# A change to a kernel

A Trainium2 kernel in Tile. Each change is traced through the code before it is run; then its result is given, and at the end why.

## The inputs

From the reference program:

~~~python
kernel_name = 'mk_flamingo_gated_d2_seqx_r4_202b23'
~~~

The reference program's inputs, by name, type and shape:

~~~text
x: float32 [16, 256, 256]
ctx_1024: float32 [16, 77, 256]
fside_BxSxS2_0: float32 [16, 256, 77]
mask_BxSxS2_ik1: int32 [16, 256, 77]
g_xattn: float32 [2]
g_ffn: float32 [2]
L0_xattn_ln1_g: float32 [256]
L0_xattn_ln1_b: float32 [256]
L0_xattn_ln2_g: float32 [256]
L0_xattn_ln2_b: float32 [256]
L0_xattn_Wq: float32 [256, 1024]
L0_xattn_Wkv: float32 [256, 2048]
L0_xattn_Wo: float32 [1024, 256]
L0_ffn_router_w: float32 [8, 256]
L0_ffn_expert_weights: float32 [8, 256, 256]
L1_xattn_wq_k: float32 [256, 256]
L1_xattn_wq_b: float32 [256]
L1_xattn_wk_k: float32 [256, 256]
L1_xattn_wk_b: float32 [256]
L1_xattn_wv_k: float32 [256, 256]
L1_xattn_wv_b: float32 [256]
L1_xattn_wo_k: float32 [256, 256]
L1_xattn_wo_b: float32 [256]
L1_ffn_Wq: float32 [256, 512]
L1_ffn_Wk: float32 [256, 512]
L1_ffn_Wv: float32 [256, 512]
L1_ffn_Wqa: float32 [256, 64]
L1_ffn_Wqb: float32 [64, 512]
L1_ffn_Wka: float32 [256, 64]
L1_ffn_Wkb: float32 [64, 512]
L1_ffn_Wg1a: float32 [256, 16]
L1_ffn_Wg1b: float32 [16, 512]
L1_ffn_bg1: float32 [512]
L1_ffn_Wg2a: float32 [256, 16]
L1_ffn_Wg2b: float32 [16, 512]
L1_ffn_bg2: float32 [512]
L1_ffn_We: float32 [256, 4]
L1_ffn_Wga: float32 [256, 64]
L1_ffn_Wgb: float32 [64, 512]
L1_ffn_norm_w: float32 [64]
L1_ffn_Wo: float32 [512, 256]
~~~

## The kernel

This version passes the check below. Parts that the changes do not touch are left out, as marked.

~~~python
from contextlib import ExitStack
import numpy as np
import concourse.bass as bass
import concourse.tile as tile
from concourse import mybir
from concourse._compat import with_exitstack
from concourse.masks import make_identity
F32 = mybir.dt.float32
I32 = mybir.dt.int32
AF = mybir.ActivationFunctionType
ALU = mybir.AluOpType
AX = mybir.AxisListType
PSUM = bass.MemoryType.PSUM
P = 128
B, S, D = 16, 256, 256
# ... lines 16 to 26 left out
    def __init__(self, tc, engine, tied=True):
        self.tc, self.engine, self.tied = tc, engine, tied
# ... lines 29 to 33 left out
def flamingo_kernel(tc: tile.TileContext, t, out):
    nc = tc.nc
    with tc.tile_pool(name="flag", bufs=1) as fp:
        check = {n: fp.tile(shape, F32, tag=n, name=n) for n, shape in (
            ("esum", [P, 2 * S]), ("rsum", [P, S]), ("most", [P, 2 * B]), ("uneven", [P, B]),
            ("gates", [P, 2 * B]), ("second", [P, 16]), ("logs", [P, 2 * B]),
# ... lines 40 to 48 left out
def layers(ctx: ExitStack, tc: tile.TileContext, t, out, check):
# ... lines 50 to 63 left out
    def load_w(name, rows, cols, pool=cp):
        w = pool.tile([P, rows // P, cols], F32, tag=name, name=name)
        src = t[name].rearrange("(k p) f -> p k f", p=P)
        step = min(rows // P, max(1, (1 << 20) // (P * cols * 4)))
        for k in range(0, rows // P, step):
            nc.sync.dma_start(out=w[:, k:k + step, :], in_=src[:, k:k + step, :])
# ... lines 70 to 112 left out
        before, offs = (ws1.tile(shape, F32, tag=n, name=n) for n, shape in (
            ("before", [P, 5, 32]), ("offs", [P, 2, 2, 8])))
# ... lines 115 to 123 left out
    ident = const("ident", [P, P])
    make_identity(nc, ident)
# ... lines 126 to 139 left out
    def layernorm(dst, src, p, n):
# ... lines 141 to 143 left out
        for i in range(n):
            dve3.bn_stats(bst[:p, i, :], src[:, i, :])
            dve3.bn_aggr(mv[:p, i, :], bst[:p, i, :])
        rsqrt_eps(rstd[:p, :n], mv[:p, :n, 1], 1.0, n, p)
        for i in range(n):
            dve3.tensor_scalar(dst[:, i, :], src[:, i, :], mv[:p, i, 0:1], rstd[:p, i:i + 1],
                                    ALU.subtract, ALU.mult)
    def moments(src, p=P, n=2, by_act=False):
# ... lines 152 to 154 left out
        for i in range(n):
            dve.bn_stats(bst[:p, i, :], src[:, i, :])
# ... lines 157 to 168 left out
    def normed(dst, src, mv, rs, p=P, n=2):
        for i in range(n):
            act.activation(dst[:, i, :], src[:, i, :], AF.Identity, bias=rs[:p, 1, i:i + 1],
# ... lines 172 to 177 left out
    def softmax_last(pool, tag, src, shape):
        a = shape[1]
        mx = st.tile([P, a], F32, tag=tag + "mx", name=tag + "mx")
        dve3.tensor_reduce(mx, src, AX.X, ALU.max)
        e = pool.tile(shape, F32, tag=tag, name=tag)
        dve3.tensor_tensor(e, src, bc(mx, shape, 2), ALU.subtract)
# ... lines 184 to 200 left out
    NK, KC = S + S2, 111
    def stage0():
        with ExitStack() as sx:
# ... lines 204 to 208 left out
            def bank(name):
                return pss.tile([P, 512], F32, tag="ps", name=name)
# ... lines 211 to 218 left out
            def keys_values(b):
                kvT[b] = w2.tile([P, 2, NK], F32, tag="kvT", name="kvT")
                for k in range(2):
                    ps = bank("tr")
                    for i in range(2):
                        nc.tensor.transpose(ps[:, i * P:(i + 1) * P], xn[b][:, i, k * P:(k + 1) * P], ident)
                    nc.tensor.transpose(ps[:, S:NK], cn[b][:, 0, k * P:(k + 1) * P], ident[:S2, :S2])
# ... lines 226 to 269 left out
            def values(b, m, i, p, den):
# ... lines 271 to 273 left out
                for j in range(2):
                    ps = bank("pT")
                    for c in range(3):
                        nc.tensor.transpose(ps[:KC, c * P:(c + 1) * P], p[:, j, c * KC:(c + 1) * KC], ident)
                    src = ps[:KC, :3 * P].rearrange("p (c q) -> p c q", c=3)
                    if j == 0:
                        nc.scalar.copy(pT[:, j], src)
                    else:
                        nc.vector.tensor_copy(pT[:, j], src)
# ... lines 283 to 291 left out
            def project(b):
                for i in range(2):
                    oT = w2.tile([P, 8, P], F32, tag="oT", name="oT")
                    for h in range(2):
                        ps = bank("oT")
                        for m in range(4):
                            nc.tensor.transpose(ps[:, m * P:(m + 1) * P],
                                                o[b][:, i, (4 * h + m) * P:(4 * h + m + 1) * P], ident)
# ... lines 300 to 325 left out
    class Route:
# ... lines 327 to 335 left out
        def norm(self, b):
            self.xn[b] = ws1.tile([P, 2, D], F32, tag=f"rxn{b % 2}", name="rxn")
            normed(self.xn[b], xs[b], *self.mv.pop(b))
        def turn(self, b, bank, portion=None):
# ... lines 340 to 347 left out
            for k in range(2):
                for i in range(2):
                    pe.transpose(ps[:, (2 * k + i) * P:(2 * k + i + 1) * P], xn[:, i, k * P:(k + 1) * P], ident)
            act.copy(xnT, ps.rearrange("p (k s) -> p k s", k=2))
        def logits(self, b, bank):
            ps, xnT = bank("rt"), self.xnT.pop(b)
# ... lines 354 to 362 left out
        def exps(self, b):
            z = self.ps.pop(b)[:, :, :8]
# ... lines 365 to 385 left out
        def weigh(self, b):
            (h1, h2), (m2, den) = self.hs[b], self.m2.pop(b)
# ... lines 388 to 404 left out
        def weighted(self, b):
            if b < 0:
                return []
            w, add, xn = self.e.pop(b), self.add.pop(b), self.xn.pop(b)
# ... lines 409 to 423 left out
        def place(self, b):
            (_, h1, h2), ps, count = self.hs.pop(b), self.ps.pop(b), check["rows"][:, b // 8]
            base = st.tile([P, 2, 2, 8], F32, tag="base", name="base")
            at = st.tile([P, 2, 2, 2, 8], F32, tag="at", name="at")
            row = st.tile([P, 2, 2, 2], F32, tag="row", name="row")
# ... lines 429 to 443 left out
        def next_gather(self):
            if not self.gathers:
                return
            b, i, k = self.gathers.pop(0)
# ... lines 448 to 463 left out
    def stage0_fast():
        with ExitStack() as sx:
# ... lines 466 to 469 left out
                return pairs.tile([P, 2, 512], F32, tag="ps", name=name)
            def bank(name):
                return pair(name)[:, 0, :]
# ... lines 473 to 486 left out
            def normed_y(b):
                y[b] = w1.tile([P, 2, D], F32, tag="y", name="y")
                normed(y[b], xs[b], *mvs.pop((b, "x")))
            def normed_all(b):
                xn[b] = w1.tile([P, 2, D], F32, tag="xn", name="xn")
                normed(xn[b], y.pop(b), *mvs.pop((b, "y")))
                if b in c_new:
                    n = c_count(c_new[b])
                    cn[b] = w1.tile([P, 1, D], F32, tag="cn", name="cn")
                    normed(cn[b][:n], cs[b][:n].unsqueeze(1), *mvs.pop((b, "c")), n, 1)
            def turn(b):
# ... lines 498 to 501 left out
                for k in range(2):
                    ps = both[:, k, :]
                    for i in range(2):
                        pe.transpose(ps[:, i * P:(i + 1) * P], xn[b][:, i, k * P:(k + 1) * P], ident)
                    if n:
                        pe.transpose(ps[:, S:S + n], cn[b][:n, 0, k * P:(k + 1) * P], ident[:n, :n])
# ... lines 508 to 528 left out
            def all_values(b, turns=lambda *a: None, between=()):
# ... lines 530 to 546 left out
                for c in range(2):
# ... lines 548 to 552 left out
                    if between:
                        between.pop(0)()
# ... lines 555 to 569 left out
            def scores(b, g):
                x_qk = qk.pop((b, g))
# ... lines 572 to 639 left out
            def warm(src, n):
                ps = bank("warm")
                for _ in range(n):
                    pe.matmul(ps[:, :D], ones, src, start=True, stop=True)
# ... lines 644 to 714 left out
            return pss.tile([P, 512], F32, tag="ps", name=name)
# ... lines 716 to 722 left out
    def w3_load(name, shape, src=None):
        x = c3(name, shape)
        src = t[src or name]
        weights.append((x, src if len(src.shape) == len(shape) else src.rearrange("(k p) f -> p k f", p=P)))
# ... lines 727 to 735 left out
    def load_weights(n):
        for x, src in weights[:n]:
            nc.sync.dma_start(out=x, in_=src)
# ... lines 739 to 741 left out
    def normed_T(pool, bank, xn):
        xnT = pool.tile([P, 2, S], F32, tag="xnT", name="xnT")
        ps = bank("tr")
        for k in range(2):
            for i in range(2):
                nc.tensor.transpose(ps[:, (2 * k + i) * P:(2 * k + i + 1) * P], xn[:, i, k * P:(k + 1) * P], ident)
        nc.scalar.copy(xnT, ps.rearrange("p (k s) -> p k s", k=2))
        return xnT
    def stage1():
        with ExitStack() as sx:
# ... lines 752 to 754 left out
            def bank(name):
                return pss.tile([P, 512], F32, tag="ps", name=name)
            def route(b):
# ... lines 758 to 760 left out
                ps = bank("rt")
# ... lines 762 to 805 left out
    def stage2():
        with ExitStack() as sx:
# ... lines 808 to 811 left out
            def bank(name):
                return pss.tile([P, 512], F32, tag="ps", name=name)
            def prepare(b):
# ... lines 815 to 825 left out
                for k in range(2):
                    nc.tensor.transpose(ps[:, k * S2:(k + 1) * S2], cs[b][:, k * P:(k + 1) * P], ident[:S2, :S2])
# ... lines 828 to 873 left out
            def values(b, i, pg, den, v):
                pT = w2.tile([S2, 16, P], F32, tag="pT", name="pT")
                for g in range(4):
                    ps = bank("pT")
                    for j in range(4):
                        nc.tensor.transpose(ps[:S2, j * P:(j + 1) * P], pg[:, 4 * g + j, :], ident)
                    src = ps[:S2, :].rearrange("p (j q) -> p j q", j=4)
                    if g == 3:
                        nc.vector.tensor_copy(pT[:, 4 * g:4 * g + 4, :], src)
                    else:
                        nc.scalar.copy(pT[:, 4 * g:4 * g + 4, :], src)
# ... lines 885 to 893 left out
                for k in range(2):
                    nc.tensor.transpose(ps[:, k * P:(k + 1) * P], o[:, k * P:(k + 1) * P], ident)
# ... lines 896 to 915 left out
    def stage1_fast(keep, prep, bank):
        with ExitStack() as sx:
# ... lines 918 to 923 left out
                return psx.tile([P, 512], F32, tag="ps", name=name)
# ... lines 925 to 935 left out
            def mask(b):
                mk = mks.pop(b)
# ... lines 938 to 974 left out
            def turned(u):
                x, _, e, lo, hi = place_of(u)
                ps = own_bank("xT")
                for i in range(lo, hi):
                    for k in range(2):
                        pe.transpose(ps[:, (2 * (i - lo) + k) * P:(2 * (i - lo) + k + 1) * P],
                                     xin[x][:, i, k * P:(k + 1) * P], ident)
# ... lines 982 to 984 left out
            def expert(u):
                x, half, e, lo, hi = place_of(u)
                ps, xt = own_bank("ex"), xT.pop(u)
# ... lines 988 to 997 left out
            last = B - 1
            half = 8 * per
            def weighted():
                for x in route.weighted(last):
                    x()
            weighted = []
            def weigh_rows(n):
                if n == 0:
                    weighted.extend(route.weighted(last))
                weighted[n]()
            steps = {0: [(route.ranks, last - 1, bank)], 1: [(route.place, last - 1), (route.stats, last)],
                     3: [(route.norm, last)], 5: [(route.turn, last, bank)], 6: [(route.logits, last, bank)],
                     7: [(route.exps, last)], 8: [(route.choose, last)], 9: [(route.weigh, last)],
                     10: [(route.ranks, last, bank), (weigh_rows, 0)], 11: [(weigh_rows, 1), (route.place, last)],
# ... lines 1012 to 1015 left out
            for n in range(4):
                steps.setdefault(2 + n, []).append((route.scatter, last - 1, n))
                steps.setdefault(13 + n, []).append((route.scatter, last, n))
# ... lines 1019 to 1044 left out
    class Prepare:
# ... lines 1046 to 1054 left out
        def norm(self, b):
            self.xn[b] = self.pool.tile([P, 2, D], F32, tag="xn", name="xn")
            normed(self.xn[b], xs[b], *self.mv.pop(b))
# ... lines 1058 to 1062 left out
        def turn(self, b):
            x, ps = self.xn.pop(b), self.bank("tr")
            xnT = self.xnT[b] = self.pool.tile([P, 2, S], F32, tag="xnT", name="xnT")
            for k in range(2):
                for i in range(2):
                    pe.transpose(ps[:, (2 * k + i) * P:(2 * k + i + 1) * P], x[:, i, k * P:(k + 1) * P], ident)
            act.copy(xnT, ps.rearrange("p (k s) -> p k s", k=2))
        def queries(self, b):
            xnT, ps = self.xnT.pop(b), self.bank("q")
# ... lines 1072 to 1078 left out
    def stage2_fast(prep, bank, begin):
        with ExitStack() as sx:
# ... lines 1081 to 1091 left out
            def scores(b, c):
# ... lines 1093 to 1101 left out
                if c == 0:
                    gpx[b] = bank("gpx")
                    act.copy(gpx[b][:S2, :S], gps.pop(b))
# ... lines 1105 to 1109 left out
            def values(b, c):
# ... lines 1111 to 1114 left out
                for lo, x in ((0, pgs.pop((b, c))), (S, es.pop((b, c)))):
# ... lines 1116 to 1124 left out
            def outputs(b, c):
                ps, rd = ods.pop((b, c))
# ... lines 1127 to 1130 left out
            def project(b):
                ps, x = bank("proj"), oT.pop(b)
# ... lines 1133 to 1176 left out
    def stage3():
        with ExitStack() as sx:
# ... lines 1179 to 1181 left out
            def bank(name):
                return pss.tile([P, 512], F32, tag="ps", name=name)
            def tokens(i):
                return slice(i * P, (i + 1) * P)
            def prepare(b):
# ... lines 1187 to 1189 left out
                low = w2.tile([P, 2, S], F32, tag="low", name="low")
                for c in range(2):
                    ps = bank("low")
# ... lines 1193 to 1195 left out
                    if c == 0:
                        nc.vector.tensor_copy(low[:, c, :], ps[:, :S])
                    else:
                        nc.vector.tensor_scalar(low[:, c, :], ps[:, :S], vec[:, V_ONE:V_ONE + 1], None, ALU.add)
                ps = bank("rt")
                for i in range(2):
                    for k in range(2):
                        nc.tensor.matmul(ps[:, 4 * i:4 * i + 4], xnT[:, k, tokens(i)], we3[:, k, :],
# ... lines 1204 to 1210 left out
                for i in range(2):
                    nc.tensor.transpose(ps[:4, i * P:(i + 1) * P], hot[:, i, :], ident)
                    nc.tensor.transpose(ps[:4, (2 + i) * P:(3 + i) * P], rw[:, i, :], ident)
# ... lines 1214 to 1216 left out
                for i in range(2):
                    nc.tensor.matmul(same[:, tokens(i)], hT[:, 0, tokens(i)], hT[:, 0, tokens(i)],
# ... lines 1219 to 1232 left out
                for i in range(2):
                    ps = bank("v")
                    for k in range(2):
                        nc.tensor.matmul(ps, xnT[:, k, tokens(i)], wv3[:, k, :], start=k == 0, stop=k == 1)
                    nc.scalar.copy(v[:, i, :], ps)
                    ps = bank("k2")
                    nc.tensor.matmul(ps, low[64:P, 0, tokens(i)], lbk[64:P, :], start=True, stop=True)
# ... lines 1240 to 1251 left out
                    for n, (lo, hi) in enumerate(((64, 81), (96, 113), (0, 64))):
                        ps = bank("z")
                        nc.tensor.matmul(ps, low[lo:hi, 1, tokens(i)], lbg[lo:hi, :], start=True, stop=True)
# ... lines 1255 to 1264 left out
                return b, xnT, low, em, am, v, k2, gk, gw, o
            def factors(m, n, xnT, low, em, k2, gk):
# ... lines 1267 to 1273 left out
                else:
                    for i in range(2):
                        nc.tensor.transpose(kq[:, tokens(i)], k2[:, i, cols], ident)
                    nc.tensor.matmul(kq[:, S:], lbk[:64, cols], low[:64, 0, :], start=True, stop=True)
# ... lines 1278 to 1321 left out
            def finish(b, gw, o):
# ... lines 1323 to 1332 left out
                for i in range(2):
                    ps = bank("oT")
                    for m in range(4):
                        nc.tensor.transpose(ps[:, m * P:(m + 1) * P], o[:, i, m * P:(m + 1) * P], ident)
# ... lines 1337 to 1346 left out
            for u in range(B):
                b, xnT, low, em, am, v, k2, gk, gw, o = ahead
                ready, done = None, []
                for m in range(4):
                    for n in range(2):
                        f = factors(m, n, xnT, low, em, k2, gk)
                        if ready is not None:
                            done.append(products(*ready, am))
                        ready = f
                        if len(done) == 2:
                            values(m - 1, *done, v, o)
                            done = []
                    if m == 0 and ended is not None:
                        finish(*ended)
                    if m == 1 and b + 1 < B:
                        ahead = prepare(b + 1)
                done.append(products(*ready, am))
                values(3, *done, v, o)
                ended = b, gw, o
            finish(*ended)
    def stage3_fast(early_bank):
        with ExitStack() as sx:
            w0 = w1 = sx.enter_context(tc.tile_pool(name="f3w0", bufs=1, side="right", reuse_waits="tile"))
            pss = None
            def of(b):
                return w1 if b % 2 else w0
            def bank(name):
                return pss.tile([P, 512], F32, tag="ps", name=name) if pss else early_bank(name)
            def tokens(i):
                return slice(i * P, (i + 1) * P)
            def matmul(*a, **k):
                tc.keep_in_program_order(nc.tensor.matmul(*a, **k))
            def transpose(*a):
                tc.keep_in_program_order(nc.tensor.transpose(*a))
            halves = w1.tile([P, P], F32, tag="halves", name="halves")
            nc.sync.dma_start(out=halves, in_=t["halves"])
            lbg2 = w1.tile([P, 512], F32, tag="lbg2", name="lbg2")
            nc.sync.dma_start(out=lbg2[:64], in_=t["lbg"][64:P, :])
            nc.sync.dma_start(out=lbg2[64:], in_=t["lbg"][:64, :])
            low2 = w1.tile([64, P], F32, tag="low2", name="low2")
            wo = w1.tile([P, 4, D], F32, tag="wo", name="wo")
            hots = [w1.tile([P, 2, 4], F32, tag=f"hot{n}", name=f"hot{n}") for n in range(2)]
            xn, xnT, low, lg, hT, em, am, lowd = {}, {}, {}, {}, {}, {}, {}, {}
            v, gw, u_, oT = {}, {}, {}, {}
            mvs = {}
            def bias(b):
                pool.tensor_tensor(xs[b], xs[b], bc(gbo, [P, 2, D], 1), ALU.add)
            def stats(b):
                mvs[b] = moments(xs[b])
            def norm(b):
                x = xn[b] = w0.tile([P, 2, D], F32, tag="xn", name="xn")
                mv, rs = mvs.pop(b)
                for i in range(2):
                    dve.tensor_scalar(x[:, i, :], xs[b][:, i, :], mv[:, i, 0:1], rs[:, 0, i:i + 1],
                                      ALU.subtract, ALU.mult)
            def norm_ahead(b):
                xn[b] = w0.tile([P, 2, D], F32, tag="xn", name="xn")
                every = "p i (k d) -> p i k d"
                normed(xn[b].rearrange("p k (i d) -> p i k d", i=2), xs[b].rearrange(every, k=2), *mvs.pop(b))
            def turn(b):
                xnT[b] = of(b).tile([P, 2, S], F32, tag="xnT", name="xnT")
                ps = bank("tr")
                for k in range(2):
                    for i in range(2):
                        transpose(ps[:, (2 * k + i) * P:(2 * k + i + 1) * P], xn[b][:, i, k * P:(k + 1) * P], ident)
                act3.copy(xnT[b], ps.rearrange("p (k s) -> p k s", k=2))
            def turn_ahead(b):
                xnT[b] = of(b).tile([P, 2, S], F32, tag="xnT", name="xnT")
                y = w1.tile([P, 4, P], F32, tag="turned", name="turned")
                dve3.transpose(y.rearrange("p x d -> p (x d)"), xn[b].rearrange("p k d -> p (k d)"))
                to = xnT[b].rearrange("p k (i s) -> p (k i) s", i=2)
                for q in range(0, P, 32):
                    for r in range(0, P, 32):
                        nc.sync.dma_start(out=to[r:r + 32, :, q:q + 32], in_=y[q:q + 32, :, r:r + 32])
            def lows(b):
                low[b] = of(b).tile([P, 2, S], F32, tag="low", name="low")
                ps = bank("low")
                for c in range(2):
                    for k in range(2):
                        matmul(ps[:, c * S:(c + 1) * S], la[:, k, c * P:(c + 1) * P], xnT[b][:, k, :],
                                         start=k == 0, stop=k == 1)
                dve3.tensor_copy(low[b][:, 0, :], ps[:, :S])
                dve3.tensor_scalar(low[b][:, 1, :], ps[:, S:], vec[:, V_ONE:V_ONE + 1], None, ALU.add)
                lowd[b] = of(b).tile([P, S], F32, tag="lowd", name="lowd")
                nc.sync.dma_start(out=lowd[b][64:], in_=low[b][:64, 1, :])
                if b > 0:
                    for r in range(0, 64, 32):
# ... lines 1434 to 1449 stand in the diff
                dve.reciprocal(den, den)
            def route(b):
                e, shape = e_.pop(b), [P, 2, 4]
                dve.tensor_tensor(e, e, bc(den_.pop(b), shape, 2), ALU.mult)
                m, q, c = (st.tile(x, F32, tag=n, name=n) for n, x in (("em", [P, 2]), ("eq", shape), ("ec", [P, 2])))
                dve.tensor_reduce(m, e, AX.X, ALU.max)
                first = bc(prio[:, 4:], shape, 1)
                dve.tensor_tensor(q, e, bc(m, shape, 2), ALU.is_equal)
                dve.tensor_tensor(q, q, first, ALU.mult)
                dve.tensor_reduce(c, q, AX.X, ALU.max)
                dve.tensor_tensor(q, q, bc(c, shape, 2), ALU.is_equal)
                dve.tensor_tensor(hots[b % 2], q, e, ALU.mult)
            def gates(b, i):
                if i == 0:
                    lg[b] = of(b).tile([P, 2, 2, 512], F32, tag="lg", name="lg")
                for n, (lo, hi) in enumerate(((64, 81), (96, 113))):
                    ps = bank("z")
                    matmul(ps, low[b][lo:hi, 1, tokens(i)], lbg[lo:hi, :], start=True, stop=True)
                    act3.activation(lg[b][:, i, n, :], ps, AF.Exp, scale=-1.0)
            def all_gates(b):
                lg[b] = of(b).tile([P, 2, 2, 512], F32, tag="lg", name="lg")
                two = psa.tile([P, 2, 512], F32, tag="sc", name="sc")
                one = [bank("z"), bank("z")]
                for i in range(2):
                    for n, (lo, hi) in enumerate(((0, 17), (32, 49))):
                        x, w = (low2[lo:hi, :], lbg2[lo:hi, :]) if i else (low[b][64 + lo:64 + hi, 1, tokens(0)],
                                                                         lbg[64 + lo:64 + hi, :])
                        matmul(two[:, n, :] if i else one[n], x, w, start=True, stop=True)
                act3.activation(lg[b][:, 0, 0, :], one[0], AF.Exp, scale=-1.0)
                act3.activation(lg[b][:, 1], two, AF.Exp, scale=-1.0)
                z_[b, "z"] = one[1]
            def gates_end(b):
                act3.activation(lg[b][:, 0, 1, :], z_.pop((b, "z")), AF.Exp, scale=-1.0)
            def gate_logs(b, i):
                act3.activation(lg[b][:, i], lg[b][:, i], AF.Ln, bias=1.0)
            def steepest(b, i):
                dve3.tensor_reduce(check["gates"][:, 2 * b + i:2 * b + i + 1],
                                        lg[b][:, i].rearrange("p n f -> p (n f)"), AX.X, ALU.max)
            def turn_hot(b):
                ps = bank("hT")
                for i in range(2):
                    transpose(ps[:4, tokens(i)], hots[b % 2][:, i, :], ident)
                z_[b, "hot"] = ps
            def turned_hot(b):
                hT[b] = of(b).tile([4, S], F32, tag="hT", name="hT")
                dve3.tensor_copy(hT[b], z_.pop((b, "hot"))[:4, :S])
            def pairs(b):
                x, both = hT.pop(b), bank("both")
                matmul(both[:, 0:S], x[:, :P], x, start=True, stop=True)
                matmul(both[:, S:3 * P], x[:, P:], x[:, P:], start=True, stop=True)
                em[b] = of(b).tile([P, 2, P], F32, tag="em", name="em")
                dve3.scalar_tensor_tensor(em[b], both.rearrange("p (i s) -> p i s", i=2)[:, :, :P], 0.0, dmask,
                                          ALU.is_gt, ALU.mult)
                am[b] = of(b).tile([P, 384], F32, tag="am", name="am")
                dve3.tensor_tensor(am[b], both[:, :384], amask, ALU.mult)
            def vals(b):
                v[b] = of(b).tile([P, 2, 512], F32, tag="v", name="v")
                for i in range(2):
                    ps = bank("v")
                    for k in range(2):
                        matmul(ps, xnT[b][:, k, tokens(i)], wv3[:, k, :], start=k == 0, stop=k == 1)
                    act3.copy(v[b][:, i, :], ps)
            def outgates(b):
                gw[b] = w2.tile([P, 4, S], F32, tag="gw", name="gw")
                two = [bank("zg"), bank("zg")]
                for i in range(2):
                    for h, (w, x) in enumerate(((lbg[0:64], low[b][0:64, 1, :]), (lbg2[64:], lowd[b][64:]))):
                        m = 2 * i + h
                        matmul(two[h][:, i * S:(i + 1) * S], w[:, m * P:(m + 1) * P], x, start=True, stop=True)
                for h, ps in enumerate(two):
                    e, zs = (w2.tile([P, 512], F32, tag=n, name=n) for n in ("eg", "zs"))
                    act3.activation(e, ps, AF.Exp, scale=-1.0)
                    act3.copy(zs, ps)
                    z_[b, h] = zs, e
            def outgates_end(b, h):
                zs, e = z_.pop((b, h))
                act3.activation(e, e, AF.Ln, bias=1.0)
                act3.activation(e, e, AF.Exp, scale=-1.0)
                pool3.tensor_tensor(gw[b][:, h::2, :], *(x.rearrange("p (m s) -> p m s", m=2) for x in (zs, e)), ALU.mult)
            def place(p):
                b, m = p // 4, p % 4
                return b, m, slice(m * P, (m + 1) * P)
            ee, kq, gq, gz, e2, fq, fk, rd, at, o = {}, {}, {}, {}, {}, {}, {}, {}, {}, {}
            def keys_queries(p):
                b, m, cols = place(p)
                kq[p] = psu.tile([P, 512], F32, tag="kq", name="kq")
                for w, lo in ((wk3, 0), (wq3, S)):
                    for k in range(2):
                        matmul(kq[p][:, lo:lo + S], w[:, k, cols], xnT[b][:, k, :],
                                         start=k == 0, stop=k == 1)
            def decays(p):
                b, m, cols = place(p)
                gq[p] = psu.tile([P, 512], F32, tag="gq", name="gq")
                gz[p] = psu.tile([P, 512], F32, tag="gz", name="gz")
                for n, (ps, mask) in enumerate(((gq[p], dmask), (gz[p], em[b]))):
                    for i in range(2):
                        matmul(ps[:, tokens(i)], lg[b][:, i, n, cols], mask[:, i, :], start=True, stop=True)
                    ee[p, n] = w2.tile([P, 2, S], F32, tag=f"ee{n}", name=f"ee{n}")
                    act3.activation(ee[p, n][:, 0, :], ps[:, :S], AF.Exp)
                    act3.activation(ee[p, n][:, 1, :], ps[:, :S], AF.Exp, scale=-1.0)
            def second(p):
                b, m, cols = place(p)
                matmul(gq[p][:, S:], lbk[:64, cols], low[b][:64, 0, :], start=True, stop=True)
                if b + (m > 0) < B:
                    keys_ahead(*((b + 1, m - 1) if m else (b, 3)), gz[p][:, S:])
                gz.pop(p)
            def keys_ahead(b, m, ps):
                if b not in e2:
                    e2[b] = w2.tile([P, 4, S], F32, tag="e2", name="e2")
                matmul(ps, lbk[64:P, m * P:(m + 1) * P], low[b][64:P, 0, :], start=True, stop=True)
                act3.activation(e2[b][:, m, :], ps, AF.Exp)
            def shares(b):
                ps = bank("den")
                x = e2[b].rearrange("p m (i q t) -> p (m i) q t", i=2, q=4)
                for q in range(4):
                    matmul(ps[32 * q:32 * q + 32, :S], halves[:, 48:80], x[:, :, q, :], start=True, stop=True)
                z_[b, "den"] = ps
            def shares_end(b):
                ps = z_.pop((b, "den"))
                den = w2.tile([P, 8, 32], F32, tag="dens", name="dens")
                dve3.transpose(den.rearrange("p x j -> p (x j)"), ps[:, :S])
                rd[b] = st.tile([P, 8, 2], F32, tag="kden", name="kden")
                flat = rd[b].rearrange("p x j -> p (x j)")
                most = check["second"].rearrange("p (x j) -> p x j", j=2)
                dve3.tensor_tensor(most, most, den[:, :, 0::16], ALU.max)
                dve3.reciprocal(rd[b], den[:, :, 0::16])
                pool3.tensor_tensor(check["rsum"][:, :16], check["rsum"][:, :16], flat, ALU.add)
            def factors(p):
                fk[p, 0] = w2.tile([P, 2, S], F32, tag="f0", name="f0")
                dve3.tensor_tensor(fk[p, 0], kq.pop(p).rearrange("p (w s) -> p w s", w=2), ee.pop((p, 0)),
                                        ALU.mult)
                fq[p, 0] = fk[p, 0][:, 1, :]
                fk[p, 0] = fk[p, 0][:, 0, :]
            def factors_second(p):
                e = ee.pop((p, 1))
                fk[p, 1] = w2.tile([P, S], F32, tag="k1", name="k1")
                b, m, _ = place(p)
                pool3.tensor_tensor(fk[p, 1], e2[b][:, m, :], e[:, 0, :], ALU.mult)
                fq[p, 1] = w2.tile([P, S], F32, tag="q1", name="q1")
                dve3.tensor_tensor(fq[p, 1], gq.pop(p)[:, S:], e[:, 1, :], ALU.mult)
            def products(p, n):
# ... lines 1591 to 1596 stand in the diff
                        matmul(ps[:, j, lo + i * P:hi + i * P], k[r, tokens(i)], q[r, lo:hi],
                                         start=True, stop=True)
                z_[p, n, "sc"] = ps
            def masked(p, n):
                b, m, cols = place(p)
                ps = z_.pop((p, n, "sc"))
                a = w2.tile([P, 2, 384], F32, tag=f"at{n}", name=f"at{n}")
                if n == 0:
                    at[p] = a
                    dve3.tensor_tensor(a, ps[:, :, :384], bc(amask, [P, 2, 384], 1), ALU.mult)
                else:
                    r = rd[b][:, 2 * m:2 * m + 2, :]
                    for lo, hi, i in ((0, S, 0), (S, 3 * P, 1)):
                        for j in range(2):
                            dve3.scalar_tensor_tensor(a[:, j, lo:hi], ps[:, j, lo:hi], r[:, i, j:j + 1],
                                                           am[b][:, lo:hi], ALU.mult, ALU.mult)
                    if p == last - 1:
                        at[p] = a
                        return
                    pool3.tensor_tensor(at[p], at[p], a, ALU.add)
            def values(p, first=True, end=True):
                b, m, cols = place(p)
                if m % 2 == 0:
                    o[b, m // 2] = psu.tile([P, 512], F32, tag="o", name="o")
                ps, a = o[b, m // 2], at[p] if not end else at.pop(p)
                base = m % 2 * S
                for i, (lo, hi, to) in enumerate(((0, S, base), (S, 3 * P, base + P))):
                    for j in range(2):
                        h = slice((2 * m + j) * 64, (2 * m + j + 1) * 64)
                        matmul(ps[64 * j:64 * j + 64, to:base + S], v[b][:, i, h], a[:, j, lo:hi],
                                         start=first and i == 0, stop=end and i == 1)
            sq = {}
            def squares(b, mp):
                if mp == 0:
                    u_[b] = w2.tile([P, 4, S], F32, tag="u", name="u")
                    oT[b] = u_[b]
                ps = o.pop((b, mp))
                sq[b, mp] = w2.tile([P, 512], F32, tag="sq", name="sq")
                act3.activation(sq[b, mp], ps, AF.Square)
                z_[b, mp, "o"] = ps
            def gated(b, mp):
                ps = z_.pop((b, mp, "o"))
                dve3.tensor_tensor(u_[b][:, 2 * mp:2 * mp + 2, :].rearrange("p m s -> p (m s)"), ps,
                                        gw[b][:, 2 * mp:2 * mp + 2, :].rearrange("p m s -> p (m s)"), ALU.mult)
            def scaled(b, mp, by=pool3, beside=()):
                ps = bank("ms")
                matmul(ps, halves, sq.pop((b, mp)), start=True, stop=True)
                for x in beside:
                    x()
                r = w2.tile([P, 512], F32, tag="r", name="r")
                act3.activation(r, ps, AF.Ln, bias=eps, scale=1.0 / 64,
                                     accum_out=check["logs"][:, 2 * b + mp:2 * b + mp + 1])
                act3.activation(r, r, AF.Exp, scale=-0.5)
                by.tensor_tensor(oT[b][:, 2 * mp:2 * mp + 2, :].rearrange("p m s -> p (m s)"),
                                        u_[b][:, 2 * mp:2 * mp + 2, :].rearrange("p m s -> p (m s)"), r, ALU.mult)
            def project(b):
                ps = bank("proj")
                for i in range(2):
                    for m in range(4):
                        matmul(ps[:, i * D:(i + 1) * D], oT[b][:, m, tokens(i)], wo[:, m, :],
                                         start=m == 0, stop=m == 3)
                dve3.scalar_tensor_tensor(xs[b], ps.rearrange("p (i d) -> p i d", i=2), gate[:, 3:4], xs[b],
                                               ALU.mult, ALU.add)
                nc.sync.dma_start(out=out[b].rearrange("(c p) d -> p c d", p=P), in_=xs[b])
            pp = {}
            def project_part(b, i, h):
                if h == 0:
                    pp[i] = psu.tile([P, 512], F32, tag=("kq", "gq")[i], name=("kq", "gq")[i])
                for m in (2 * h, 2 * h + 1):
                    matmul(pp[i][:, :D], oT[b][:, m, tokens(i)], wo[:, m, :], start=m == 0, stop=m == 3)
                if h == 1:
                    dve3.scalar_tensor_tensor(xs[b][:, i, :], pp[i][:, :D], gate[:, 3:4], xs[b][:, i, :],
                                              ALU.mult, ALU.add)
                    nc.sync.dma_start(out=out[b, tokens(i)], in_=xs[b][:, i, :])
            def warm():
                ps = bank("warm")
                for _ in range(2):
                    matmul(ps, ones, v[B - 1][:, 0, :], start=True, stop=True)
            start = {2: [(turn_hot, 1)]}
            copies = {2: [(turned_hot, 1)]}
            middle = {0: [(lows, 1)], 1: [(all_gates, 1)], 2: [(pairs, 1)], 3: [(scaled, 0, 0)]}
            rest = {0: [(bias, 2)], 1: [(route, 1), (stats, 2)], 2: [(turn_ahead, 2), (steepest, 1, 0)], 3: [(steepest, 1, 1)]}
            late = {1: [(scaled, -1, 1)], 2: [(project, -1)], 3: [(vals, 1)]}
            behind_mask = {0: [(route_logits, 1)]}
            by_rows = {0: [(outgates, 0)], 1: [(gates_end, 1)]}
            logs = {0: [(route_sums, 1), (outgates_end, 0, 0)], 1: [(norm_ahead, 2), (outgates_end, 0, 1), (gate_logs, 1, 0)], 2: [(gate_logs, 1, 1)]}
            def run(steps, p):
                for f, d, *a in steps.get(p % 4, ()):
                    if 0 <= p // 4 + d < B:
                        f(p // 4 + d, *a)
            for x in free:
# ... lines 1688 to 1694 stand in the diff
                yield
            psu = sx.enter_context(tc.tile_pool(name="f3psu", bufs=1, space=PSUM, side="right", reuse_waits="tile"))
            keys_queries(0)
            for f, *a in ((turn_hot, 0), (turned_hot, 0), (stats, 1), (pairs, 0), (norm, 1), (steepest, 0, 0),
                          (steepest, 0, 1)):
                f(*a)
            yield
            w1 = sx.enter_context(tc.tile_pool(name="f3w1", bufs=1, reuse_waits="tile"))
            w2 = sx.enter_context(tc.tile_pool(name="f3w2", bufs=2, reuse_waits="tile"))
            psa = sx.enter_context(tc.tile_pool(name="f3psa", bufs=1, space=PSUM, reuse_waits="tile"))
            pss = sx.enter_context(tc.tile_pool(name="f3ps", bufs=2, space=PSUM, reuse_waits="tile"))
            last = 4 * B
            decays(0)
            for m in range(0, 3, 2):
                ps = bank("k2")
                for n in range(m, min(m + 2, 3)):
                    keys_ahead(0, n, ps[:, n % 2 * S:n % 2 * S + S])
            second(0)
            factors(0)
            factors_second(0)
            dve3.tensor_scalar(wo, wo3, vec[:, V_NW:V_NW + 1], None, ALU.mult)
            def summed(p):
                values(p - 1)
                if p % 2 == 0:
                    squares((p - 1) // 4, (p - 1) % 4 // 2)
            for p in range(last):
                if p == 0:
                    turn(1)
                run(start, p)
                if p % 4 == 0:
                    shares(p // 4)
                if 0 < p:
                    masked(p - 1, 1)
                run(copies, p)
                if p % 4 == 0:
                    shares_end(p // 4)
                if 1 < p and p % 2 == 1:
                    gated((p - 2) // 4, (p - 2) % 4 // 2)
                if p + 1 < last:
                    keys_queries(p + 1)
                run(middle, p)
                run(rest, p)
                if p + 1 < last:
                    decays(p + 1)
                run(late, p)
                products(p, 0)
                masked(p, 0)
                run(behind_mask, p)
# ... lines 1743 to 1749 stand in the diff
                    second(p + 1)
                    factors_second(p + 1)
                run(logs, p)
                products(p, 1)
                if 0 < p and not inside:
                    summed(p)
            b, p = B - 1, last - 1
            values(p, end=False)
            masked(p, 1)
            project_part(b, 0, 0)
            values(p, first=False)
            ends = Verdict()
            ends.part("esum", "most", "uneven", "second", "rows")
            squares(b, 1)
            gated(b, 1)
            ends.part("rsum", "gates", "rsum2", "rsum0")
            scaled(b, 1, dve3, [lambda: project_part(b, 1, 0), warm])
            for i in range(2):
                project_part(b, i, 1)
            ends.part("logs")
            ends.end(bank("verdict"))
    class Verdict:
        bounds = {"esum": E_MOST, "rsum": R_MOST, "most": E_MOST, "uneven": 0.5, "second": E_MOST, "logs": E_MOST,
                  "gates": G_MOST, "rows": ROWS + 0.5, "rsum2": R_MOST, "rsum0": R_MOST}
        def __init__(self):
            self.r, self.n = st.tile([P, 10], F32, tag="vr", name="vr"), 0
        def part(self, *names):
            for name in names:
                r = self.r[:, self.n:self.n + 1]
                dve.tensor_reduce(r, check[name], AX.XY if name == "rows" else AX.X, ALU.max)
                dve.tensor_scalar(r, r, self.bounds[name], None, ALU.is_lt)
                self.n += 1
        def end(self, ps):
            r = self.r
            assert self.n == len(self.bounds)
            dve.tensor_reduce(r[:, 0:1], r, AX.X, ALU.min)
            dve.tensor_scalar(r[:, 0:1], r[:, 0:1], 0.0, None, ALU.is_equal)
            pe.matmul(ps[0:1, 0:1], r[:, 0:1], ones[:, 0:1], start=True, stop=True)
            dve.tensor_copy(check["bad"], ps[0:1, 0:1])
    if fast:
        with tc.tile_pool(name="ctx_side", bufs=1) as keep, tc.tile_pool(name="f12w2", bufs=2) as keep2:
            prep = Prepare(keep, keep2, shared_bank)
            stage1_fast(keep, prep, shared_bank)
            s1.close()
            last_stage = stage3_fast(shared_bank)
            next(last_stage)
            stage2_fast(prep, shared_bank, last_stage)
            next(last_stage)
        s_banks.close()
        for _ in last_stage:
            pass
    else:
        stage1()
        s1.close()
        stage2()
        s12.close()
        stage3()
def _arrays(i):
    f = {k: np.asarray(v) for k, v in i.items()}
    z = np.zeros
    def cols(v):
        return v.reshape(-1, P).T
    one = z((P, 1), np.float32)
    one[[80, 112]] = 1.0
    vec = np.concatenate(
        [cols(f["L0_xattn_ln1_g"]), cols(f["L0_xattn_ln1_b"]), cols(f["L0_xattn_ln2_g"]), cols(f["L0_xattn_ln2_b"]),
         cols(f["L1_xattn_wq_b"]), cols(f["L1_xattn_wk_b"]),
         np.concatenate([f["L1_ffn_norm_w"]] * 2)[:, None], one,
         np.broadcast_to(np.stack([f["g_xattn"][0], f["g_ffn"][0], f["g_xattn"][1], f["g_ffn"][1]]), (P, 4))], axis=1)
    la = np.concatenate([f["L1_ffn_Wqa"], f["L1_ffn_Wka"], f["L1_ffn_Wga"], f["L1_ffn_Wg1a"], z((D, 1), np.float32),
                         f["L1_ffn_We"], z((D, 11), np.float32), f["L1_ffn_Wg2a"], z((D, 16), np.float32)], axis=1)
    lbk = np.concatenate([f["L1_ffn_Wqb"], f["L1_ffn_Wkb"]], axis=0)
    lbg = np.concatenate([f["L1_ffn_Wgb"], f["L1_ffn_Wg1b"], f["L1_ffn_bg1"][None], z((15, 512), np.float32),
                          f["L1_ffn_Wg2b"], f["L1_ffn_bg2"][None], z((15, 512), np.float32)], axis=0)
    r = np.arange(P)
    s, u, h = r[:, None], r[None, :], r[None, :64]
    chunk = (s // 64 == u // 64) & (s <= u)
    rest = (s > h) & (s < 64)
    dmask = np.stack([np.concatenate([chunk, rest, s > u], axis=1),
                      np.concatenate([chunk, rest, s <= u], axis=1)], axis=1)
# ... lines 1830 to 1866 left out
~~~

## The check

Each version is built for the chip and then run in the instruction-level simulator with its race detector on. The run must end, and the outputs must be finite and agree with the reference within bounds. A version can fail by a data race, a semaphore race, a deadlock, NaN or inf, wrong values, a read of memory that it has not written, or a refusal by the build. The simulator fills memory that was never written with NaN and refuses most reads of bytes that still belong to an earlier tile. Tile gives a tile its slot at its first write; tiles of one tag take their slots in the order in which the code first writes them, while other ready work may be reordered; a deadlock over slots is found when the kernel is built.

## Change 1, to the kernel above

~~~diff
--- before.py
+++ after.py
@@ -1434,16 +1434,21 @@
                         dve3.tensor_scalar(low2[r:r + 32, :], ps[64 + r:96 + r, S + P:],
                                            vec[64 + r:96 + r, V_ONE:V_ONE + 1], None, ALU.add)
             e_, den_, z_ = {}, {}, {}
+            def route_rows(b, ps):
+                for i in range(2):
+                    transpose(ps[:, 64 * i:64 * i + 64], low[b][64:P, 1, tokens(i)], ident[64:P, 64:P])
+                z_["rt"] = ps
             def route_logits(b):
-                ps = bank("rt")
-                for i in range(2):
-                    transpose(ps[:, 64 * i:64 * i + 64], low[b][64:P, 1, tokens(i)], ident[64:P, 64:P])
-                src = ps[:, :P].rearrange("p (i e) -> p i e", i=2)[:, :, 17:21]
+                ps = z_.pop("rt")
+                src = ps.rearrange("p (i e) -> p i e", i=2)[:, :, 17:21]
                 mx = st.tile([P, 2], F32, tag="emx", name="emx")
                 dve.tensor_reduce(mx, src, AX.X, ALU.max)
                 e = e_[b] = st.tile([P, 2, 4], F32, tag="e", name="e")
                 dve.tensor_tensor(e, src, bc(mx, [P, 2, 4], 2), ALU.subtract)
                 act.activation(e, e, AF.Exp)
+            def route_first(b):
+                route_rows(b, bank("rt")[:, :P])
+                route_logits(b)
             def route_sums(b):
                 den = den_[b] = st.tile([P, 2], F32, tag="eden", name="eden")
                 dve.tensor_reduce(den, e_[b], AX.X, ALU.add)
@@ -1591,6 +1596,8 @@
                 b, m, cols = place(p)
                 q, k = fq.pop((p, n)), fk.pop((p, n))
                 ps = psa.tile([P, 2, 512], F32, tag="sc", name="sc")
+                if n == 0 and m == 0 and b + 1 < B:
+                    route_rows(b + 1, ps[:, 1, 384:])
                 for lo, hi, i in ((0, S, 0), (P, S, 1)):
                     for j in range(2):
                         r = slice(64 * j, 64 * j + 64)
@@ -1688,7 +1695,7 @@
                 x.tied = True
             yield
             for group in (((bias, 0), (stats, 0)), ((norm, 0),), ((turn, 0),), ((lows, 0),), ((gates, 0, 0),),
-                          ((gate_logs, 0, 0), (route_logits, 0)), ((route_sums, 0), (gates, 0, 1)),
+                          ((gate_logs, 0, 0), (route_first, 0)), ((route_sums, 0), (gates, 0, 1)),
                           ((route, 0), (vals, 0), (gate_logs, 0, 1), (bias, 1))):
                 for f, *a in group:
                     f(*a)
@@ -1743,7 +1750,7 @@
                 if p + 1 < last:
                     factors(p + 1)
                 run(by_rows, p)
-                inside = p % 4 in (1, 2) and p + 1 < last
+                inside = p % 4 > 0 and p + 1 < last
                 if inside:
                     summed(p)
                 if p + 1 < last:
~~~

### Trace

1. The hunks in order.
- Hunk 1: the two transposes leave `route_logits` for `route_rows(b, ps)`, which stores `z_["rt"] = ps`. `route_logits` pops it and rearranges a 128-column view. `route_first` runs both on `bank("rt")[:, :P]`.
- Hunk 2: `products(p, 0)` with m == 0 and b + 1 < B calls `route_rows(b + 1, ps[:, 1, 384:])`. This is the `sc` tile of `psa` (bufs=1, [P, 2, 512] fp32, two banks), second bank, columns 384..511.
- Hunk 3: the preamble calls `route_first(0)`.
- Hunk 4: `inside` now also holds for p % 4 == 3, so `summed(p)` moves ahead of `second(p + 1)`. It touches psu tag `o`, w2 tags `at0`, `sq`, `u`.
- Side effect: for b ≥ 1 one `bank` allocation of pss tag `ps` per batch disappears.

2. Shapes. `ps[:, 1, 384:]` is [128, 128]. The transposes write view columns 0..63 and 64..127, that is bank columns 384..447 and 448..511, all 128 partitions. The input `low[b][64:P, 1, tokens(i)]` is [64, 128] and the identity is [64, 64], so each output is [128, 64] fp32 and fits. `"p (i e) -> p i e", i=2` gives e = 64, and `17:21` reads bank columns 401..404 and 465..468, both written. In the preamble the view is columns 0..127 of the bank, the same bytes as before.

3. Who writes `low[b + 1]` first? At p = 0, `run(middle, p)` calls `lows(1)` ahead of `products(0, 0)`. At p = 28 it calls `lows(8)`, and `route_rows(8)` follows. At p = 60, b + 1 = 16: the hunk's guard skips, and `run` skips `route_logits(16)` through `p // 4 + d < B`. Pushes and pops of `z_["rt"]` pair up for b = 0 and for 1..15.

4. Do the score matmuls overlap the transposed columns? `ps[:, j, lo + i * P:hi + i * P]` covers 0..255 for (0, S, 0) and 256..383 for (P, S, 1). Columns 384..511 stay free. Each matmul has `start=True`. The Trainium skill, PSUM — Partial Sum Buffer, states that a first matmul clears the written-bits over the bank but not the data, and that unwritten bytes stay readable by VectorE. No group stays open in this bank, since every write is a single instruction, so its warning about two open groups does not apply. The logits survive.

5. Readers. `masked(p, 0)` reads `[:, :, :384]` on VectorE. `route_logits` then reads `src` twice on VectorE, with `tensor_reduce` and `tensor_tensor`; the latter has one PSUM input, as `mx` is in SBUF. These are reads of one tile after TensorE writes, and Tile serializes same-bank pairs of two engines within a tile. The next `sc` tile comes from `products(p, 1)`, written later in the code than `run(behind_mask, p)`. The single slot is released after both reads, and neither read needs anything from `products(p, 1)`, so no cycle forms. At p % 4 == 1, `all_gates` takes `sc` only after `masked(p - 1, 1)`, which the diff leaves alone.

6. TensorE neighbours in the second bank. The new order in `products(p, 0)` with m == 0 is:
- T0, T1: transposes, operands on partitions 64..127, second bank, columns 384..511.
- M1: j = 0, `k[r, ...]` with r = 0:64, first bank.
- M2: j = 1, r = 64:128, second bank.
- M3: j = 0, first bank.
- M4: j = 1, second bank.

Do two row tiles write one bank? The Trainium skill, TensorE: Matmul & The Clock Gate, takes the row tile from the partition where the operands start in SBUF. T0, T1, M2 and M4 all start at partition 64 with 64 rows, so they share one row tile and one bank. M1 and M3 use row tile 0 and only the first bank. The PSUM page's warning about different row tiles in one bank is met by the index `1` in `ps[:, 1, 384:]`, which matches `j = 1` and `slice(64 * j, 64 * j + 64)`. Index 0 would have collided with M1.

7. Neighbours before T0. The preceding TensorE work is `decays(p + 1)`, into psu `gq` and `gz` (`late` has no entry 0), which are other live tiles and so other banks. The previous owner of the slot is `products(p - 1, 1)`. Its writes are read by `masked(p - 1, 1)` on VectorE before release, so T0 starts behind a wait that implies their completion. At p = 0 the tile is the first `sc` of `psa`.

8. Ring of pss `ps` (bufs=2) with `rt` removed. The loop's sequence by p % 4:
- 0: `den`, `low`, `zg`, `zg`.
- 1: `z`, `z`, `ms`.
- 2: `hT`, `both`, `proj`.
- 3: `ms`, `v`, `v`.

The first `zg` previously waited for `low` and the second for `rt`. They now wait for `den` (read in `shares_end`) and `low` (read in `lows`), both earlier in the code. The two `z` tiles wait for the two `zg` tiles, read by `act3` inside `outgates`, as before. `ms` waits for `one[0]`, read in `all_gates`, while `one[1]` is held to `gates_end`, at p % 4 == 1. Every release precedes its waiter. For b = 15 nothing changes, since `rt` was never taken there.

9. Hunk 4. Newly inside: p = 3, 7, …, 59. For p = 63, p + 1 < 64 fails, so the late call remains. At p = 0 `inside` is false and `0 < p` blocks the late call. Each p in 1..63 still gets exactly one `summed`.
- p = 3: `values(2)` has m = 2 and allocates `o[0, 1]` (psu, bufs=1). The earlier `o[0, 0]` is read by `squares` at p = 2 and by `gated(0, 0)` at the top of p = 3, under `1 < p and p % 2 == 1`. Both precede the new position, so the slot frees.
- p is odd, so `squares` is not called.
- `at[2]` is complete after `masked(2, 1)` at the top of p = 3. `v[0]` comes from the preamble.
- p = 31 and p = 59 repeat this with b = 7 and b = 14.

10. `v` with bufs=1. `vals(b + 1)` runs in `late` at p % 4 == 3, ahead of both the old and the new position of `values(p - 1)`, which reads `v[b]`. `of(b)` alternates between `w1` and `w0`, so `v[b + 1]` waits on `v[b - 1]`, last read at p = 4b. The move crosses only `second(p + 1)`, `factors_second(p + 1)`, `run(logs, p)` (no entry 3) and `products(p, 1)`. These touch `gq`, `gz`, `e2`, `k1`, `q1` and `sc`, none of which `values` uses. `at0` has two slots and `at[p - 1]` is only released earlier.

11. Row tiles around the moved `values`. Its matmuls use all 128 operand partitions and write `o` at partitions 64·j. They are followed by `second`, which writes `gq` (rows 0..63) and `gz` (rows 64..127), each in a tile of its own. No bank is shared.

12. Space. No tile is added, and PSUM use is unchanged. The definitions of `dve`, `dve3` and `act` are left out; both vector names issue reads that follow `products(p, 0)` in the code.

13. Weighing. No fault is certain and none was followed to a failure. The riskiest new access is the pair of transposes into the second bank of `sc`, beside the score matmuls. It is closed by `r = slice(64 * j, 64 * j + 64)` with j = 1 sharing the row tile, and by the matmul columns ending at 383. The forecast is a pass.

Verdict before the run: it passes the check (chance of passing: 82 in 100).

### Result

The version passed the check. It also gave the right result on a Trainium2 chip.

## Why change 1 passed

A near version failed with a data race:

~~~text
PsumBankConflict: PSUM bank conflict (core 0): PE WRITE(sc_11478) and the earlier PE WRITE(sc_11478) both use PSUM bank 0, partitions 0-31, and nothing orders them: the earlier instruction is PE instruction #5187 and engine PE is only synchronized with PE instructions through #5181. PSUM collision: two Tensor Engine matmuls from different row tiles (stationary operands at SBUF partitions 64 and 0, tiling mode 64x128) write the same PSUM bank quadrant (partitions 0-127 and 0-127) without ordering. The PE array runs different row tiles of one tiling mode concurrently; on trn2 this is NRT error 1004 (PSUM_COLLISION) at 4 or more fp32 columns per matmul and silently wrong sums at 1-2 columns.
[cut]
~~~

From that version to this one:

~~~diff
--- before.py
+++ after.py
@@ -1598,5 +1598,5 @@
                 ps = psa.tile([P, 2, 512], F32, tag="sc", name="sc")
                 if n == 0 and m == 0 and b + 1 < B:
-                    route_rows(b + 1, ps[:, 0, 384:])
+                    route_rows(b + 1, ps[:, 1, 384:])
                 for lo, hi, i in ((0, S, 0), (P, S, 1)):
                     for j in range(2):
~~~

The exposed place is `route_rows(b + 1, ps[:, 1, 384:])`. It puts two TensorE transposes into the `sc` tile that the score matmuls write next.

The rule comes from the Trainium skill, PSUM — Partial Sum Buffer: two TensorE writes from different row tiles of one tiling mode must not reach one bank and quadrant unordered. The near version's message states the same rule.

The transposes take `low[b][64:P, 1, tokens(i)]` and `ident[64:P, 64:P]`, so their operands start at partition 64. With `r = slice(64 * j, 64 * j + 64)`, the matmuls into `ps[:, 1, ...]` also start at partition 64, and those into `ps[:, 0, ...]` start at 0. Index `1` therefore keeps one row tile per bank. The matmuls cover columns 0..383 and the transposes 384..511, and `start=True` clears bits, not data, so the logits survive.

The near version had `ps[:, 0, 384:]`. Its message names two PE writes to `sc_11478` in bank 0, with stationary operands at partitions 64 and 0. The pair is likely a transpose and a `j = 0` matmul. The earlier write is #5187, and PE is synchronized only through #5181. Disjoint columns and `keep_in_program_order` did not order them. Before the change, the transposes wrote their own `bank("rt")` tile.

The trace in hindsight. Step 6 decided it: the index `1` in `ps[:, 1, 384:]` matches `j = 1` and the row tile at partition 64. Its remark "Index 0 would have collided" is borne out by the near version's message. 

Step 12 rested on the left-out definitions of `dve`, `dve3` and `act`. Step 8 assumed that the two `ps` slots alternate strictly, and it omitted the `tr` bank of `turn(1)` at p = 0. The build and run settle that neither the shortened `ps` sequence nor the earlier `summed(p)` deadlocks. The chip run gave the right result.

To carry over. When a transpose or matmul is moved into spare columns of a PSUM bank that other matmuls write, compare the SBUF start partition of its operands with theirs, bank by bank. Writes from different row tiles of one tiling mode to one quadrant need different banks, a wait or an explicit drain, even when their columns are disjoint.
